# A change to a kernel

A Trainium2 kernel in raw Bass. Each change is traced through the code before it is run; then its result is given, and at the end why.

## The inputs

The reference program's inputs, by name, type and shape:

~~~text
L0_attn_x: float32 [2, 1024, 128]
L0_attn_Wq: float32 [128, 128]
L0_attn_Wk: float32 [128, 128]
L0_attn_Wv: float32 [128, 128]
L0_attn_Wbeta: float32 [128, 32]
L0_attn_bbeta: float32 [32]
L0_attn_Wo: float32 [128, 128]
L0_attn_bo: float32 [128]
L0_attn_ln_gamma: float32 [128]
L0_attn_ln_beta: float32 [128]
L0_ffn_router_w: float32 [8, 128]
L0_ffn_w1: float32 [8, 128, 512]
L0_ffn_w2: float32 [8, 512, 128]
L0_c: float32 [2, 128]
L0_wmod: float32 [128, 768]
~~~

## The kernel

This version passes the check below. Parts that the changes do not touch are left out, as marked.

~~~python
import numpy as np
import concourse.bass as bass
from concourse import mybir
from contextlib import ExitStack
F32 = mybir.dt.float32
BF16 = mybir.dt.bfloat16
U32 = mybir.dt.uint32
ALU = mybir.AluOpType
ACT = mybir.ActivationFunctionType
AX = mybir.AxisListType
P = 128
B, S, DM = 2, 1024, 128
H, DH, C = 16, 8, 2
HC = H * C
ROPE_HALF = DH // 2
NE, FF = 8, 512
TOPK = 2
# ... lines 18 to 22 left out
LOGIT_MAX = float(np.log(0.999 / 0.001))
TG = 4
GPB = S // (TG * P)
GROUPS = B * GPB
BLK = 32
BPT = P // BLK
# ... lines 29 to 36 left out
PW = HP * E1
NB = TG * BPT
GT = TG * P
RW = DM + 2
# ... lines 41 to 43 left out
ROWS = 12 * 512
# ... lines 45 to 59 left out
WALL = 3 * DM + HC
# ... lines 61 to 97 left out
class Event:
    def __init__(self, sem, per, ahead):
        self.sem, self.per, self.ahead = sem, per, per if ahead else 0
    def now(self, step, k=None):
        return step * self.per + (self.ahead + (self.per if k is None else k))
    def before(self, step, k=None):
        assert self.ahead
        return step * self.per + (self.per if k is None else k)
class Part:
    def __init__(self, g, step, lo, hi, banks):
        self.g, self.step, self.lo, self.hi = g, step, lo, hi
        self.n = hi - lo
        self.tiles = range(lo, hi)
        self.T_y, self.T_o, self.T_n, self.T_l, self.T_h = banks
        self.stats = 2 * (2 * lo + 1) if lo else 0
def program(nc, x_d, wall_d, wo_d, rows_d, rwt_d, w1_d, w2_d, ct_d, wmod_d, const_d, bo_d, out_d):
    x_v = x_d.rearrange("b (g t p) c -> (b g) p t c", t=TG, p=P)
    out_v = out_d.rearrange("b (g t p) c -> (b g) p t c", t=TG, p=P)
    disp_d = nc.dram_tensor("dispatched", [ROWS, RW], F32, kind="Internal").ap()
# ... lines 117 to 123 left out
    with ctx:
        def sb(name, shape, dt=F32):
            return ctx.enter_context(nc.sbuf_tensor(name, shape, dt))
        def sem(name):
            return ctx.enter_context(nc.semaphore(name))
        ahead_of = {"dve": [], "act": [], "pe": [], "pool": [], "sp": []}
        def event(name, per, ahead=None):
            e = Event(sem(name), per, ahead)
            if ahead:
                ahead_of[ahead].append(e)
            return e
# ... lines 135 to 141 left out
        ones_row = sb("ones_row", [1, P])
        vec_row = sb("vec_row", [1, ROWV])
        bias_row = sb("bias_row", [1, TG * HC])
        wall = sb("wall", [P, WALL])
# ... lines 146 to 153 left out
        modc = sb("modc", [P, 4, GROUPS])
# ... lines 155 to 158 left out
        gate_b = sb("gate_b", [P, B, GPB, DM])
# ... lines 160 to 164 left out
        def carver():
            at = [0]
# ... lines 167 to 184 left out
        n1 = carve(TG, DM)
        hT = sb("hT", [P, GT])
        h_keep = sb("h_keep", [P, GT])
        bo_col = sb("bo_col", [P, 1])
        raw = carve(TG, 3 * DM)
        zl = sb("zl", [P, TG, HC])
        ze = sb("ze", [P, TG, HC])
        rate = sb("rate", [P, TG, HC])
# ... lines 193 to 199 stand in the diff
        m3 = carve(TG, 2 * H, ROPE_HALF)
        m4 = carve(TG, 2 * H, ROPE_HALF)
# ... lines 202 to 213 left out
        state = carve(NB, 2, PW)
# ... lines 215 to 221 left out
        z3 = sb("z3", [P, TG, DM])
        x2 = sb("x2", [P, TG, DM])
# ... lines 224 to 230 stand in the diff
        ef = sb("ef", [P, TG, TOPK])
        oh = sb("oh", [P, TG, TOPK, NE])
        msk = sb("msk", [P, TG, NE], BF16)
        pre = sb("pre", [P, TG + 1, NE], BF16)
        rm = sb("rm", [P, TG, TOPK, NE])
# ... lines 236 to 242 stand in the diff
        dp = sb("dp", [P, TG])
        w0 = sb("w0", [P, TG])
# ... lines 245 to 247 left out
        xb = carve(2, CT, RW)
# ... lines 249 to 261 left out
        ps = ctx.enter_context(nc.psum_tensor("ps", [P, 8, 512], F32))
        S_ps = ps[:, 0:NHG, 0:P]
        D_ps = ps[:, 0:NHG, P:2 * P]
        T4 = ps[:, 4, :]
        T5 = ps[:, 5, :]
# ... lines 267 to 272 stand in the diff
        s_ms = sem("memsets")
        s_bo = sem("bo_in")
# ... lines 275 to 277 left out
        s_filled = sem("dram_filled")
# ... lines 279 to 289 left out
        keep_done = event("h_kept", 1)
        dec_done = event("decays_kept", 1)
# ... lines 292 to 297 left out
        hT_done = event("hT_done", 1)
        proj = event("proj_ps", TG)
        logits = event("decay_logits_ps", 1)
        raw_done = event("raw_done", TG)
# ... lines 302 to 310 left out
        rope_a = event("rope_dve", 2)
        rope_b = event("rope_pool", 2)
        rot_done = event("rot_done", 2)
# ... lines 314 to 333 left out
        st_done = event("state_done", 2 * NB, "dve")
        sbd_done = event("state_masked", TG)
        att_ps = event("attention_ps", TG, "pe")
# ... lines 337 to 341 left out
        o_ps = event("wo_ps", 1, "pe")
# ... lines 343 to 348 left out
        row_done = event("h2_rows", 2, "act")
        gh_done = event("gated_h2", 1)
# ... lines 351 to 358 left out
        slot_steps = event("slot_steps", 6, "dve")
        idx_done = event("slot_index", 1)
        dl_done = event("logit_gap", 1)
        de_done = event("gap_exp", 1)
        wrow_done = event("row_weights", 2)
        prow_done = event("row_ids", 1)
        pid_next = event("ids_next", 1)
        scat = event("dispatched_rows", 16 * TG * TOPK)
        rows_left = event("rows_left", 1, "sp")
        w1_in = [event(f"w1_in{u}", 16) for u in range(2)]
        w2_in = [event(f"w2_in{u}", 16) for u in range(2)]
        xb_in = [event(f"xb_in{u}", 16) for u in range(2)]
        s_lastx, s_lastT, s_lastT_sb = sem("last_in"), sem("last_T"), sem("last_T_sb")
# ... lines 372 to 382 left out
        s_yb = [sem(f"pairs_in{g}") for g in range(GROUPS)]
        s_ys, s_yg, s_yo = sem("pairs_sum"), sem("pairs_gated"), sem("out_ready")
        s_pys, s_pyg, s_pyo = sem("pool_pairs_sum"), sem("pool_pairs_gated"), sem("pool_out_ready")
        s_out = sem("out_written")
# ... lines 387 to 398 stand in the diff
            return a + 1 + (a > LAST_AT)
        def output_gate(g):
            return gate_b[:].rearrange("p b g c -> p (b g) c")[:, g:g + 1, :].to_broadcast([P, TG, DM])
# ... lines 402 to 408 left out
        def _(sp):
# ... lines 410 to 425 left out
            for n in range(12):
                sp.dma_start(disp_d[512 * n:512 * n + 512, :].rearrange("(p a) c -> p (a c)", a=4),
                              fill[:].rearrange("p a c -> p (a c)")).then_inc(s_filled, 16)
            for n in range(4):
                sp.dma_start(pair_d[1024 * n:1024 * n + 1024, :].rearrange("(p a) c -> p (a c)", a=8), zero[:]).then_inc(s_filled, 16)
            for g in range(GROUPS - 1):
                sp.wait_ge(scat.sem, scat.now(g))
                sp.sem_inc(rows_left.sem, 1)
            sp.wait_ge(scat.sem, scat.now(GROUPS - 1))
            def slots(e):
                return disp_d[bass.ds(e * CAP, CM), :].rearrange("(p a) c -> p (a c)", a=CT)
            sp.dma_start(xb[:, 0, :, :].rearrange("p a c -> p (a c)"), slots(0)).then_inc(xb_in[0].sem, 16)
            sp.dma_start(lastx[:], disp_d[0:NE * CAP, :].rearrange("(e s) c -> e s c", s=CAP)[:, CM, :]).then_inc(s_lastx, 16)
            sp.dma_start(xb[:, 1, :, :].rearrange("p a c -> p (a c)"), slots(1)).then_inc(xb_in[1].sem, 16)
# ... lines 440 to 472 left out
        def _(pool):
            g_ = nc.gpsimd
            g_.memset(half_neg[:], -0.5).then_inc(s_ms, 1)
            g_.memset(one_neg[:], -1.0).then_inc(s_ms, 1)
            g_.memset(ones_row[:], 1.0).then_inc(s_ms, 1)
            g_.memset(ones_col[:], 1.0).then_inc(s_ms, 1)
            g_.memset(ones_b[:], 1.0).then_inc(s_ms, 1)
            start_ahead(pool, "pool")
            pool.wait_ge(s_ms, 5)
            def inv_std(p, n):
                pool.wait_ge(stats_b.sem, stats_b.now(p.g, p.stats + (n + 1) * (2 * p.n + 1)))
# ... lines 484 to 501 stand in the diff
                return v[:, bass.ds(g, 1), :].rearrange("p g (t c) -> p (g t) c", c=DM)
            def rope_products(g):
                pool.wait_ge(raw_done.sem, raw_done.now(g))
                uv = raw[:, :, 0:2 * DM].rearrange("p t (h r d) -> p t h r d", r=2, d=ROPE_HALF)
                g_.tensor_tensor(m3[:], uv[:, :, :, 0, :], rope_table("sin", g), ALU.mult).then_inc(rope_b.sem, 1)
                g_.tensor_tensor(m4[:], uv[:, :, :, 1, :], rope_table("cos", g), ALU.mult).then_inc(rope_b.sem, 1)
# ... lines 508 to 512 left out
            def query_factors(g):
                pool.wait_ge(ex_done.sem, ex_done.now(g))
                g_.tensor_tensor(fq[:], ex[:, 0:TG * HC].unsqueeze(2).to_broadcast([P, TG * HC, NSUB]),
                                 K["qmask"].unsqueeze(1).to_broadcast([P, TG * HC, NSUB]), ALU.mult).then_inc(fq_done.sem, 1)
            def keys_decayed(g):
                pool.wait_ge(phi_done.sem, phi_done.now(g))
                for t in range(TG):
                    f = ex[:, (2 * TG + t) * HC:(2 * TG + t + 1) * HC].rearrange("p (h c) -> p h c", c=C)
                    g_.tensor_tensor(ks[:, t], phi[:, t, H:2 * H, :].unsqueeze(2).to_broadcast([P, H, C, DH]),
                                     f.unsqueeze(3).to_broadcast([P, H, C, DH]), ALU.mult).then_inc(ks_done.sem, 1)
            def mask_states(g, t):
                pool.wait_ge(st_done.sem, st_done.now(g, made(BPT * t + BPT - 1, 1)))
                if t >= 2:
                    pool.wait_ge(att_ps.sem, att_ps.now(g, t - 1))
                else:
                    pool.wait_ge(att_ps.sem, att_ps.before(g, TG - 1 + t))
                pairs = [P, BPT * 2, SW // PW, PW]
                g_.tensor_tensor(sbd[:, t % 2].rearrange("p j a (h w) -> p (j a) h w", w=PW),
                                 state[:, BPT * t:BPT * (t + 1)].rearrange("p j a w -> p (j a) w").unsqueeze(2).to_broadcast(pairs),
# ... lines 532 to 543 stand in the diff
                if more:
                    inv_std(whole(g), 0)
                    mask_states(n, 0)
# ... lines 547 to 560 stand in the diff
                pool.wait_ge(stats_a.sem, stats_a.now(0 if n == 0 else GROUPS - 1))
                g_.tensor_tensor(rstd[:, at], ve[:, at], half_neg[:, at], ALU.pow).then_inc(s_rstd, 1)
            pool.wait_ge(s_const, 16)
            rope_products(0)
            query_factors(0)
# ... lines 566 to 595 left out
        def _(act):
            a_ = nc.scalar
# ... lines 598 to 600 left out
            a_.activation(c_e[:], c_s[:], ACT.Exp, scale=-1.0).then_inc(s_ce, 1)
            def rows_of(v, g):
                return v[:, bass.ds(g, 1), :].rearrange("p g (t c) -> p (g t) c", c=DM)
            def normalised(g):
                act.wait_ge(s_shift, 2 if g else 1)
                at = bass.ds(g + 1, 1)
                for t in range(TG):
                    a_.activation(n1[:, t, :], rows_of(X, g)[:, t, :], ACT.Identity, bias=shift[:, at, t],
                                  scale=rstd[:, at, t]).then_inc(n1_done.sem, 1)
# ... lines 610 to 620 stand in the diff
                act.wait_ge(zexp.sem, zexp.now(g))
                a_.activation(rate[:], ze[:], ACT.Ln, bias=1.0).then_inc(rate_done.sem, 1)
            def factors(g):
                act.wait_ge(expo_ps.sem, expo_ps.now(g))
                for i in range(NSUB):
                    f = a_.activation(fk[:].rearrange("p t h i -> p (t h) i")[:, :, i], T5[:, i * TG * HC:(i + 1) * TG * HC],
# ... lines 627 to 635 stand in the diff
            def query_factors_T(g):
                act.wait_ge(tfq.sem, tfq.now(g))
                for j in range(HG):
                    f = a_.mul(fqx[:, :, :, j, :].rearrange("p t b s -> p (t b) s"),
                               T5.rearrange("p (n s) -> p n s", s=BLK), K["hmask"][:, j:j + 1])
                f.then_inc(fqx_done.sem, 1)
            def keys_T(g):
                act.wait_ge(tk.sem, tk.now(g))
                a_.copy(kT[:], T4).then_inc(kT_done.sem, 1)
# ... lines 645 to 655 left out
            def copy_scores(g, t):
# ... lines 657 to 659 left out
                else:
                    act.wait_ge(w_done.sem, w_done.before(g, TG - 1 + t))
                a_.copy(s_sb[:, t % 2], S_ps).then_inc(s_copied.sem, 1)
            def output_T(p):
                act.wait_ge(yT_ps.sem, yT_ps.now(p.step))
                a_.copy(yT[:, p.lo * P:p.hi * P], p.T_y[:, p.lo * P:p.hi * P]).then_inc(yT_done.sem, 1)
            def second_input(p):
                act.wait_ge(n2T.sem, n2T.now(p.step))
                at = bass.ds(p.g, 1)
# ... lines 669 to 710 stand in the diff
                    output_T(half_b)
                    pair_rows(half_a)
                    gap(half_a)
                    second_input(half_b)
                    pair_rows(half_b)
# ... lines 716 to 723 left out
            factors(0)
            feature_exp(0)
            query_factors_T(0)
            keys_T(0)
            values(0)
# ... lines 729 to 734 stand in the diff
            act.preload_act_table(ACT.Silu)
            for i in range(NE // 2):
                for u in range(2):
                    for k, (f, n) in enumerate(UPS):
                        c0, cn = NHALF[n]
                        act.wait_ge(up_ps[u].sem, up_ps[u].now(i, k + 1))
                        if k == 0:
                            act.wait_ge(r_ps[u].sem, r_ps[u].before(i))
                            act.wait_ge(last_done[u].sem, last_done[u].before(i))
                        a_.activation(hid[:, u, f, c0:c0 + cn], ps[:, k % 4, 0:cn], ACT.Silu).then_inc(hid_done[u].sem, 1)
        @block.vector
        def _(dve):
# ... lines 747 to 756 left out
            def layernorm(src, at, done, first, lo=0, hi=TG, ready=None):
# ... lines 758 to 761 left out
                for t in range(lo, hi):
                    dve.wait_ge(done, first + (t - lo + 1))
                    apart(dve)
                    v_.bn_aggr(mv[:, at, t, :], st6[:, at, t, :]).then_inc(done, 1)
                dve.wait_ge(done, first + 2 * (hi - lo))
                v_.tensor_scalar(ve[:, at, lo:hi], mv[:, at, lo:hi, 1], LN_EPS, None, ALU.add).then_inc(done, 1)
# ... lines 768 to 772 left out
            def shifts(n, lo, hi):
                dve.wait_ge(s_rstd, n)
# ... lines 775 to 781 stand in the diff
                uv = raw[:, :, 0:2 * DM].rearrange("p t (h r d) -> p t h r d", r=2, d=ROPE_HALF)
                v_.tensor_tensor(m1[:], uv[:, :, :, 0, :], rope_table("cos", g), ALU.mult).then_inc(rope_a.sem, 1)
                v_.tensor_tensor(m2[:], uv[:, :, :, 1, :], rope_table("sin", g), ALU.mult).then_inc(rope_a.sem, 1)
            def block_rates(g):
# ... lines 786 to 799 stand in the diff
                                        rot[:].rearrange("p t h d -> p (t h d)"), ALU.min, ALU.max).then_inc(phi_done.sem, 1)
            def decayed_queries(g):
                dve.wait_ge(phi_done.sem, phi_done.now(g))
                dve.wait_ge(ex_done.sem, ex_done.now(g))
                for t in range(TG):
                    f = ex[:, (TG + t) * HC:(TG + t + 1) * HC].rearrange("p (h c) -> p h c", c=C)
                    v_.tensor_tensor(qi[:, t], phi[:, t, 0:H, :].unsqueeze(2).to_broadcast([P, H, C, DH]),
                                     f.unsqueeze(3).to_broadcast([P, H, C, DH]), ALU.mult).then_inc(qi_done.sem, 1)
# ... lines 808 to 816 left out
            def states(g, t, first=False):
                dve.wait_ge(u_ps.sem, u_ps.now(g, t + 1))
                for j in range(BPT):
                    n = BPT * t + j
                    for a in range(2):
                        if n:
                            dve.wait_ge(st_done.sem, st_done.now(g, made(n, a)))
                        elif first:
                            dve.wait_ge(s_state0, 1)
                            dve.wait_ge(dec_done.sem, dec_done.now(g))
                        else:
                            dve.wait_ge(carry_done.sem, carry_done.now(g - 1))
                            dve.wait_ge(dec_done.sem, dec_done.now(g))
# ... lines 830 to 836 stand in the diff
                if t >= 2:
                    dve.wait_ge(att_ps.sem, att_ps.now(g, t - 1))
                else:
                    dve.wait_ge(att_ps.sem, att_ps.before(g, TG - 1 + t))
                v_.scalar_tensor_tensor(wts[:, t % 2].rearrange("p (a h) t -> p a (h t)", a=NHG), s_sb[:, t % 2], 0.0,
                                        D_ps, ALU.max, ALU.mult).then_inc(w_done.sem, 1)
            def normed(g, t):
                dve.wait_ge(att_ps.sem, att_ps.now(g, t + 1))
                ov_ = O_ps.rearrange("p (h e) -> p h e", e=E1)
                v_.tensor_scalar(den[:, t, :], ov_[:, :, DH], DEN_EPS, None, ALU.add).then_inc(den_done.sem, 1)
                dve.wait_ge(den_done.sem, den_done.now(g, t + 1))
                v_.reciprocal(rden[:, t, :], den[:, t, :]).then_inc(rden_done.sem, 1)
                dve.wait_ge(rden_done.sem, rden_done.now(g, t + 1))
                v_.tensor_tensor(y[:, t], ov_[:, :, 0:DH], rden[:, t, :].unsqueeze(2).to_broadcast([P, H, DH]), ALU.mult).then_inc(y_done.sem, 1)
# ... lines 851 to 868 left out
            def choice(p):
                at = slice(p.lo, p.hi)
# ... lines 871 to 894 left out
            def slot(p):
                at = slice(p.lo, p.hi)
                dve.wait_ge(rk_ps.sem, rk_ps.now(p.step))
                rkv = p.T_l[:, 64:64 + TG * NE].rearrange("p (t e) -> p t e", e=NE)
                for k in range(TOPK):
                    f = v_.tensor_tensor(rm[:, at, k, :], oh[:, at, k, :], rkv[:, at], ALU.mult)
                f.then_inc(slot_steps.sem, 1)
                dve.wait_ge(slot_steps.sem, slot_steps.now(p.step, 1))
                v_.tensor_reduce(rk[:, at], rm[:, at], AX.X, ALU.add).then_inc(slot_steps.sem, 1)
                dve.wait_ge(slot_steps.sem, slot_steps.now(p.step, 2))
# ... lines 905 to 912 stand in the diff
                v_.tensor_scalar(dp[:, at], de[:, at], 1.0, None, ALU.add).then_inc(slot_steps.sem, 1)
# ... lines 914 to 949 stand in the diff
                    second_statistics(whole(g))
                    gated(n, 1)
# ... lines 952 to 963 stand in the diff
                    second_statistics(half_a)
                    second_norm(half_a)
                    normed(g, 3)
                    choice(half_a)
                    own_norm(half_b)
# ... lines 969 to 1008 left out
            v_.tensor_copy(pid[:], K["pid"].rearrange("p (t k) -> p t k", k=TOPK)).then_inc(s_trib, 1)
# ... lines 1010 to 1014 left out
            for b in range(B):
                v_.tensor_copy(mod_b[:, b], ps[:, 2 + 4 * b:4 + 4 * b, :].rearrange("p w n -> p (w n)")[:, 0:6 * DM]).then_inc(s_gate, 1)
            features(0)
            decayed_queries(0)
            queries_T(0)
            factors_T(0)
            states(0, 0, first=True)
# ... lines 1022 to 1027 stand in the diff
            v_.tensor_scalar(gates[:], gv, -1.0, 0.25, ALU.mult, ALU.max).then_inc(s_gate, 1)
            dve.wait_ge(s_gate, 4)
            v_.tensor_tensor(gabs[:], gates[:], gv, ALU.max).then_inc(s_gate, 1)
            dve.wait_ge(s_gate, 5)
            for n in range(2):
                v_.scalar_tensor_tensor(gates[:, :, n, :], gsign[:, :, n, :], -1.0, gabs[:, :, n, :], ALU.add, ALU.mult).then_inc(s_gate, 1)
# ... lines 1034 to 1074 left out
            def last_out(u, i):
                at = i * 2 + u
# ... lines 1077 to 1108 left out
        def _(pe):
            mm = nc.tensor.matmul
# ... lines 1111 to 1113 left out
            mm(ps[:, 1, 0:ROWV], ones_row[:], vec_row[:], start=True, stop=True).then_inc(s_vecp, 1)
# ... lines 1115 to 1121 left out
            def tr(out, in_, **kw):
                return nc.tensor.transpose(out, in_, ident[0:in_.shape[0], 0:in_.shape[0]])
# ... lines 1124 to 1145 stand in the diff
                rv = rate[:].rearrange("p t h -> p (t h)")
                mm(T4[:, 448:448 + BPT], rv, K["blk"], start=True, stop=True).then_inc(sum_ps.sem, 1)
                for i in range(NSUB):
                    f = mm(T5[:, i * TG * HC:(i + 1) * TG * HC], K["gk"][:, i * P:(i + 1) * P], rv, start=True, stop=True)
                f.then_inc(expo_ps.sem, 1)
                pe.wait_ge(sums_done.sem, sums_done.now(g))
                for i, n in enumerate(("own", "cq", "ck")):
                    mm(T4[:, i * TG * HC:(i + 1) * TG * HC], K[n], rv, start=True, stop=True)
                mm(T4[:, 3 * TG * HC:3 * TG * HC + TG * 2 * BPT], K["spread"], sums[:].rearrange("p a b -> p (a b)"),
                   start=True, stop=True).then_inc(expo_ps.sem, 1)
# ... lines 1156 to 1183 left out
            def attention(g, t):
# ... lines 1185 to 1194 left out
                for h in range(H):
                    for j in range(BPT):
                        r = slice(j * BLK, (j + 1) * BLK)
                        f = mm(O_ps[r, h * E1:(h + 1) * E1], wts[r, t % 2, h, :], v1[r, t, h, :], start=False, stop=True,
                               skip_group_check=True, tile_position=(j * BLK, j * BLK))
                f.then_inc(att_ps.sem, 1)
# ... lines 1201 to 1206 stand in the diff
                    pe.wait_ge(vx_done.sem, vx_done.now(g))
                    pe.wait_ge(ks_done.sem, ks_done.now(g))
# ... lines 1209 to 1214 left out
            def scores(g, t):
                pe.wait_ge(w_done.sem, w_done.now(g, t) if t else w_done.before(g))
                apart(pe)
                def head_groups(w, j, st, mv_, **kw):
                    at = w * P
                    for hg in range(NHG):
                        r = slice(hg * 32, hg * 32 + 32)
                        f = mm(ps[j * BLK:(j + 1) * BLK, hg, at:at + P], st(r), mv_(r),
                               skip_group_check=True, tile_position=(hg * 32, j * BLK), **kw)
# ... lines 1224 to 1236 left out
            def output_T(p):
                pe.wait_ge(y_done.sem, y_done.now(p.g, p.hi))
                for t in p.tiles:
                    f = tr(p.T_y[:, t * P:(t + 1) * P], y[:, t].rearrange("p h d -> p (h d)"))
                f.then_inc(yT_ps.sem, 1)
# ... lines 1242 to 1248 left out
            def out_project(p):
                pe.wait_ge(yT_done.sem, yT_done.now(p.step))
                for t in p.tiles:
                    f = mm(p.T_o[:, t * P:(t + 1) * P], yT[:, t * P:(t + 1) * P], wo[:], start=False, stop=True,
                           skip_group_check=True)
# ... lines 1254 to 1267 left out
            def ranks(p):
                pe.wait_ge(lg_done.sem, lg_done.now(p.step))
                pe.wait_ge(pre_done.sem, pre_done.now(p.g, p.hi + 1))
                rk_o = p.T_l[:, 64 + p.lo * NE:64 + p.hi * NE]
# ... lines 1272 to 1289 stand in the diff
                    attention(g, 3)
                    key_T(n)
                    input_back(whole(g))
                    output_T(whole(g))
                    out_project(whole(g))
# ... lines 1295 to 1297 left out
                    pe.wait_ge(qiT_done.sem, qiT_done.now(n))
                    scores(n, 1)
# ... lines 1300 to 1309 stand in the diff
                    out_project(half_a)
                    attention(g, 2)
                    attention(g, 3)
                    second_T(half_a)
                    input_back(half_b)
                    output_T(half_b)
                    route(half_a)
                    out_project(half_b)
                    ranks(half_a)
                    second_T(half_b)
                    route(half_b)
# ... lines 1321 to 1328 stand in the diff
                f = mm(ps[:, 3 + 4 * b, 0:256], c_rep[:, b, :], wmod[:, 512:768], start=True, stop=True)
            f.then_inc(s_modb, 1)
            pe.wait_ge(s_small, 32)
            pe.wait_ge(s_trib, 4)
            exponents(0)
# ... lines 1334 to 1336 left out
            pe.wait_ge(s_gate, 2)
            adds(0, 0, first=True)
# ... lines 1339 to 1344 stand in the diff
            def slots_T(u, i):
                pe.wait_ge(xb_in[u].sem, xb_in[u].now(i))
                if u:
                    pe.wait_ge(bT_done[0].sem, bT_done[0].now(i))
                else:
                    pe.wait_ge(bT_done[1].sem, bT_done[1].before(i))
# ... lines 1351 to 1433 left out
~~~

## The check

Each version is built for the chip and then run in the instruction-level simulator with its race detector on. The run must end, and the outputs must be finite and agree with the reference within bounds. A version can fail by a data race, a semaphore race, a deadlock, NaN or inf, wrong values, a read of memory that it has not written, or a refusal by the build. The simulator fills memory that was never written with NaN and refuses most reads of bytes that still belong to an earlier tile.

## Change 1, to the kernel above

~~~diff
--- before.py
+++ after.py
@@ -193,7 +193,7 @@
         sums = sb("sums", [P, TG * 2, BPT])
         fk = sb("fk", [P, TG, HC, NSUB])
         ex = sb("ex", [P, 3 * TG * HC])
-        dec = sb("dec", [P, TG * 2 * BPT])
+        dec = sb("dec", [P, 2, TG * 2 * BPT])
         fq = sb("fq", [P, TG * HC, NSUB])
         m1 = carve(TG, 2 * H, ROPE_HALF)
         m2 = carve(TG, 2 * H, ROPE_HALF)
@@ -224,7 +224,7 @@
         n2 = sb("n2", [P, TG, DM])
         h2T = sb("h2T", [P, GT])
         gh = sb("gh", [P, TG, DM])
-        row = sb("row", [P, TG, TOPK, RW])
+        row = sb("row", [P, 2, TG, TOPK, RW])
         lg = sb("lg", [P, TG, NE])
         mx = sb("mx", [P, TG, NE])
         ix = sb("ix", [P, TG, NE], U32)
@@ -236,7 +236,7 @@
         rk = sb("rk", [P, TG, TOPK])
         ov = sb("ov", [P, TG, TOPK])
         sl = sb("sl", [P, TG, TOPK])
-        idx = sb("idx", [P, TG, TOPK], U32)
+        idx = sb("idx", [P, 2, TG, TOPK], U32)
         pid = sb("pid", [P, TG, TOPK])
         dl = sb("dl", [P, TG])
         de = sb("de", [P, TG])
@@ -267,6 +267,8 @@
         T6 = ps[:, 6, :]
         T7 = ps[:, 7, :]
         O_ps = ps[:, 6, 0:H * E1]
+        Z_ps = ps[:, 6, 256:256 + TG * HC]
+        T7_top = ps[:, 7, 256:512]
         U_ps = ps[:, 7, 0:2 * BPT * PW].rearrange("p (a j w) -> p a j w", a=2, w=PW)
         s_const, s_wall, s_vec, s_c, s_wmod = sem("const_in"), sem("wall_in"), sem("vec_in"), sem("c_in"), sem("wmod_in")
         s_small = sem("small_weights_in")
@@ -387,12 +389,14 @@
         def made(n, a):
             return 2 * (n - 1) + a + 1
         def whole(g):
-            return Part(g, g, 0, TG, (T6, T7, T4, T4, T5))
+            return Part(g, g, 0, TG, (T6, T7, T4, T7_top, T4))
         half_a = Part(GROUPS - 1, GROUPS - 1, 0, TG // 2, (T4, T5, T4, T4, T5))
         half_b = Part(GROUPS - 1, GROUPS, TG // 2, TG, (T6, T7, T6, T6, T7))
         def rope_table(name, g):
             v = K[name].rearrange("p (g t d) -> p g t d", g=GROUPS, t=TG)[:, bass.ds(g, 1), :, :]
             return v.rearrange("p g t d -> p (g t) d").unsqueeze(2).to_broadcast([P, TG, 2 * H, ROPE_HALF])
+        def proj_bank(g, t):
+            return ps[:, 5 - t % 2 if g else 4 + t % 2, :]
         def row_bank(u, a):
             return ps[:, 6 + (u * CT + a) % 2, :]
         def rows_made(a):
@@ -484,18 +488,19 @@
                 g_.tensor_tensor(rstd[:, 0, p.lo:p.hi], ve[:, 0, p.lo:p.hi], half_neg[:, 0, p.lo:p.hi], ALU.pow).then_inc(rstd_done.sem, 1)
             def gated_rows(p):
                 pool.wait_ge(row_done.sem, row_done.now(p.step, 1))
-                g_.tensor_tensor(gh[:, p.lo:p.hi], row[:, p.lo:p.hi, 0, 0:DM], group_table(gate_b, p.g, p.n), ALU.mult).then_inc(gh_done.sem, 1)
-            def dispatch(p):
-                pool.wait_ge(s_filled, 16 * 16)
-                pool.wait_ge(row_done.sem, row_done.now(p.step))
-                pool.wait_ge(idx_done.sem, idx_done.now(p.step))
-                pool.wait_ge(wrow_done.sem, wrow_done.now(p.step))
-                pool.wait_ge(prow_done.sem, prow_done.now(p.step))
+                g_.tensor_tensor(gh[:, p.lo:p.hi], row[:, p.g % 2, p.lo:p.hi, 0, 0:DM], group_table(gate_b, p.g, p.n), ALU.mult).then_inc(gh_done.sem, 1)
+            def dispatch(p, lo, hi):
+                if lo == p.lo:
+                    pool.wait_ge(s_filled, 16 * 16)
+                    pool.wait_ge(row_done.sem, row_done.now(p.step))
+                    pool.wait_ge(idx_done.sem, idx_done.now(p.step))
+                    pool.wait_ge(wrow_done.sem, wrow_done.now(p.step))
+                    pool.wait_ge(prow_done.sem, prow_done.now(p.step))
                 apart(pool)
-                for t in p.tiles:
+                for t in range(lo, hi):
                     for k in range(TOPK):
-                        pool.indirect_dma_start(disp_d, bass.IndirectOffsetOnAxis(ap=idx[:, t, k:k + 1], axis=0),
-                                                row[:, t, k, :], None, bounds_check=ROWS - 1, oob_is_err=False).then_inc(scat.sem, 16)
+                        pool.indirect_dma_start(disp_d, bass.IndirectOffsetOnAxis(ap=idx[:, p.g % 2, t, k:k + 1], axis=0),
+                                                row[:, p.g % 2, t, k, :], None, bounds_check=ROWS - 1, oob_is_err=False).then_inc(scat.sem, 16)
             def group_table(v, g, tiles=TG):
                 return v[:].rearrange("p b g c -> p (b g) c")[:, bass.ds(g, 1), :].to_broadcast([P, tiles, DM])
             def rows_of(v, g):
@@ -532,12 +537,16 @@
                                  K["smask"].rearrange("p (h w) -> p h w", w=PW).unsqueeze(1).to_broadcast(pairs), ALU.mult).then_inc(sbd_done.sem, 1)
             def pool_body(g, more):
                 n = g + 1
+                if more:
+                    if g:
+                        dispatch(whole(g - 1), 0, 3)
+                    rope_products(n)
+                    if g:
+                        dispatch(whole(g - 1), 3, TG)
+                    query_factors(n)
                 mask_states(g, 2)
-                if more:
-                    rope_products(n)
                 mask_states(g, 3)
                 if more:
-                    query_factors(n)
                     pool.wait_ge(u_ps.sem, u_ps.now(g))
                     keys_decayed(n)
                     residual_bias(n)
@@ -547,14 +556,17 @@
                     inv_std(whole(g), 1)
                     mask_states(n, 1)
                     gated_rows(whole(g))
-                    dispatch(whole(g))
                 else:
                     inv_std(half_a, 0)
                     inv_std(half_a, 1)
+                    pool.wait_ge(att_ps.sem, att_ps.now(g))
+                    dispatch(whole(g - 1), 0, 2)
                     inv_std(half_b, 0)
+                    dispatch(whole(g - 1), 2, 3)
                     inv_std(half_b, 1)
-                    dispatch(half_a)
-                    dispatch(half_b)
+                    dispatch(whole(g - 1), 3, TG)
+                    dispatch(half_a, half_a.lo, half_a.hi)
+                    dispatch(half_b, half_b.lo, half_b.hi)
                     gated_rows(half_a)
                     gated_rows(half_b)
             for n, at in enumerate((slice(1, 2), slice(2, GROUPS + 1))):
@@ -610,11 +622,13 @@
             def layer_input(g):
                 act.wait_ge(n1T.sem, n1T.now(g))
                 act.wait_ge(s_modc_sb, 3)
-                a_.activation(hT[:], T4, ACT.Identity, bias=modc[:, 0, bass.ds(g, 1)], scale=modc[:, 1, bass.ds(g, 1)]).then_inc(hT_done.sem, 1)
+                if g:
+                    act.wait_ge(keep_done.sem, keep_done.now(g - 1))
+                a_.activation(hT[:], T5 if g else T4, ACT.Identity, bias=modc[:, 0, bass.ds(g, 1)], scale=modc[:, 1, bass.ds(g, 1)]).then_inc(hT_done.sem, 1)
             def projections(g):
                 for t in range(TG):
                     act.wait_ge(proj.sem, proj.now(g, t + 1))
-                    a_.copy(raw[:, t, :], ps[:, 4 + t % 2, 0:3 * DM]).then_inc(raw_done.sem, 1)
+                    a_.copy(raw[:, t, :], proj_bank(g, t)[:, 0:3 * DM]).then_inc(raw_done.sem, 1)
             def softplus(g):
                 act.wait_ge(zclamp.sem, zclamp.now(g))
                 a_.activation(ze[:], zl[:], ACT.Exp, scale=-1.0).then_inc(zexp.sem, 1)
@@ -627,9 +641,9 @@
                                       ACT.Exp, bias=K["kbias"][:, i:i + 1])
                 f.then_inc(fk_done.sem, 1)
                 a_.activation(ex[:], T4[:, 0:3 * TG * HC], ACT.Exp, scale=-1.0).then_inc(ex_done.sem, 1)
-                if g:
-                    act.wait_ge(st_done.sem, st_done.now(g - 1))
-                a_.activation(dec[:], T4[:, 3 * TG * HC:3 * TG * HC + TG * 2 * BPT], ACT.Exp, scale=-1.0).then_inc(dec_done.sem, 1)
+                if g >= 2:
+                    act.wait_ge(st_done.sem, st_done.now(g - 2))
+                a_.activation(dec[:, g % 2], T4[:, 3 * TG * HC:3 * TG * HC + TG * 2 * BPT], ACT.Exp, scale=-1.0).then_inc(dec_done.sem, 1)
             def feature_exp(g):
                 act.wait_ge(rot_done.sem, rot_done.now(g))
                 a_.activation(rexp[:], rot[:], ACT.Exp, bias=one_neg[:]).then_inc(rexp_done.sem, 1)
@@ -669,42 +683,46 @@
                 a_.activation(h2T[:, p.lo * P:p.hi * P], p.T_n[:, p.lo * P:p.hi * P], ACT.Identity, bias=modc[:, 2, at], scale=modc[:, 3, at]).then_inc(h2T_done.sem, 1)
             def pair_rows(p):
                 act.wait_ge(h2_ps.sem, h2_ps.now(p.step))
-                act.wait_ge(rows_left.sem, rows_left.before(p.g))
+                if p.g >= 2:
+                    act.wait_ge(rows_left.sem, rows_left.before(p.g - 1))
                 for k in range(TOPK):
-                    a_.copy(row[:, p.lo:p.hi, k, 0:DM], p.T_h.rearrange("p (t c) -> p t c", c=DM)[:, p.lo:p.hi]).then_inc(row_done.sem, 1)
+                    a_.copy(row[:, p.g % 2, p.lo:p.hi, k, 0:DM], p.T_h.rearrange("p (t c) -> p t c", c=DM)[:, p.lo:p.hi]).then_inc(row_done.sem, 1)
             def gap(p):
                 act.wait_ge(dl_done.sem, dl_done.now(p.step))
                 a_.activation(de[:, p.lo:p.hi], dl[:, p.lo:p.hi], ACT.Exp).then_inc(de_done.sem, 1)
+            def kept_input(g):
+                act.wait_ge(hT_done.sem, hT_done.now(g))
+                a_.activation(h_keep[:], hT[:], ACT.Identity, bias=bo_col[:], scale=1.0).then_inc(keep_done.sem, 1)
             def act_body(g, more):
                 n = g + 1
+                m = g + 2
                 if more:
-                    normalised(n)
-                act.wait_ge(o_ps.sem, o_ps.before(g))
-                act.wait_ge(hT_done.sem, hT_done.now(g))
-                a_.activation(h_keep[:], hT[:], ACT.Identity, bias=bo_col[:], scale=1.0).then_inc(keep_done.sem, 1)
-                if more:
-                    act.wait_ge(keep_done.sem, keep_done.now(g))
-                    layer_input(n)
+                    projections(n)
+                    factors(n)
                 copy_scores(g, 2)
                 if more:
-                    softplus(n)
-                    projections(n)
+                    feature_exp(n)
                 copy_scores(g, 3)
                 if more:
-                    factors(n)
-                    feature_exp(n)
+                    if m < GROUPS:
+                        normalised(m)
                     query_factors_T(n)
                     keys_T(n)
+                    output_T(whole(g))
                     act.wait_ge(att_ps.sem, att_ps.now(g))
                     values(n)
-                if more:
-                    output_T(whole(g))
+                    act.wait_ge(o_ps.sem, o_ps.now(g))
+                    kept_input(n)
                     queries_T(n)
                     copy_scores(n, 0)
                     copy_scores(n, 1)
                     second_input(whole(g))
+                    if m < GROUPS:
+                        layer_input(m)
                     pair_rows(whole(g))
                     gap(whole(g))
+                    if m < GROUPS:
+                        softplus(m)
                 else:
                     output_T(half_a)
                     second_input(half_a)
@@ -729,6 +747,10 @@
             queries_T(0)
             copy_scores(0, 0)
             copy_scores(0, 1)
+            normalised(1)
+            kept_input(0)
+            layer_input(1)
+            softplus(1)
             for g in range(GROUPS - 1):
                 act_body(g, True)
             act_body(GROUPS - 1, False)
@@ -775,7 +797,7 @@
                 v_.scalar_tensor_tensor(shift[:, lo:hi], mv[:, lo:hi, :, 0], -1.0, rstd[:, lo:hi], ALU.mult, ALU.mult).then_inc(s_shift, 1)
             def clipped_logits(g):
                 dve.wait_ge(logits.sem, logits.now(g))
-                v_.tensor_scalar(zl[:].rearrange("p t h -> p (t h)"), T5[:, 0:TG * HC], -LOGIT_MAX, LOGIT_MAX,
+                v_.tensor_scalar(zl[:].rearrange("p t h -> p (t h)"), Z_ps if g else T5[:, 0:TG * HC], -LOGIT_MAX, LOGIT_MAX,
                                  ALU.max, ALU.min).then_inc(zclamp.sem, 1)
             def rope_products(g):
                 dve.wait_ge(raw_done.sem, raw_done.now(g))
@@ -786,14 +808,16 @@
                 dve.wait_ge(sum_ps.sem, sum_ps.now(g))
                 v_.tensor_tensor(sums[:], T4[:, 448:448 + BPT].unsqueeze(1).to_broadcast([P, TG * 2, BPT]),
                                  K["tile_half"].rearrange("p (a b) -> p a b", b=BPT), ALU.mult).then_inc(sums_done.sem, 1)
-            def rotated(g):
+            def rotated(g, parts=(0, 1)):
                 rv = rot[:].rearrange("p t h (r d) -> p t h r d", d=ROPE_HALF)
-                dve.wait_ge(rope_a.sem, rope_a.now(g))
                 flat = lambda m: m[:].rearrange("p t h d -> p (t h) d")
                 rv = rv.rearrange("p t h r d -> p (t h) r d")
-                v_.scalar_tensor_tensor(rv[:, :, 0, :], flat(m1), 1.0, flat(m2), ALU.add, ALU.subtract).then_inc(rot_done.sem, 1)
-                dve.wait_ge(rope_b.sem, rope_b.now(g))
-                v_.scalar_tensor_tensor(rv[:, :, 1, :], flat(m3), 1.0, flat(m4), ALU.add, ALU.add).then_inc(rot_done.sem, 1)
+                if 0 in parts:
+                    dve.wait_ge(rope_a.sem, rope_a.now(g))
+                    v_.scalar_tensor_tensor(rv[:, :, 0, :], flat(m1), 1.0, flat(m2), ALU.add, ALU.subtract).then_inc(rot_done.sem, 1)
+                if 1 in parts:
+                    dve.wait_ge(rope_b.sem, rope_b.now(g))
+                    v_.scalar_tensor_tensor(rv[:, :, 1, :], flat(m3), 1.0, flat(m4), ALU.add, ALU.add).then_inc(rot_done.sem, 1)
             def features(g):
                 dve.wait_ge(rexp_done.sem, rexp_done.now(g))
                 v_.scalar_tensor_tensor(phi[:].rearrange("p t h d -> p (t h d)"), rexp[:].rearrange("p t h d -> p (t h d)"), 1.0,
@@ -830,7 +854,7 @@
                         if n == NB - 1 and a == 0:
                             dve.wait_ge(sbd_done.sem, sbd_done.now(g, 1))
                         at = (2 * t + a) * BPT + j
-                        v_.scalar_tensor_tensor(state[:, (n + 1) % NB, a, :], state[:, n, a, :], dec[:, at:at + 1],
+                        v_.scalar_tensor_tensor(state[:, (n + 1) % NB, a, :], state[:, n, a, :], dec[:, g % 2, at:at + 1],
                                                 U_ps[:, a, j, :], ALU.mult, ALU.add).then_inc(st_done.sem, 1)
             def gated(g, t):
                 dve.wait_ge(s_copied.sem, s_copied.now(g, t + 1))
@@ -905,8 +929,9 @@
                 v_.tensor_scalar(ov[:, at], rk[:, at], float(CAP), 1e6, ALU.is_ge, ALU.mult).then_inc(slot_steps.sem, 1)
                 v_.scalar_tensor_tensor(sl[:, at], ef[:, at], float(CAP), rk[:, at], ALU.mult, ALU.add).then_inc(slot_steps.sem, 1)
                 dve.wait_ge(slot_steps.sem, slot_steps.now(p.step, 4))
-                dve.wait_ge(rows_left.sem, rows_left.before(p.g))
-                v_.tensor_tensor(idx[:, at], sl[:, at], ov[:, at], ALU.add).then_inc(idx_done.sem, 1)
+                if p.g >= 2:
+                    dve.wait_ge(rows_left.sem, rows_left.before(p.g - 1))
+                v_.tensor_tensor(idx[:, p.g % 2, at], sl[:, at], ov[:, at], ALU.add).then_inc(idx_done.sem, 1)
             def weights(p):
                 at = slice(p.lo, p.hi)
                 dve.wait_ge(de_done.sem, de_done.now(p.step))
@@ -914,36 +939,39 @@
                 dve.wait_ge(slot_steps.sem, slot_steps.now(p.step, 5))
                 v_.reciprocal(w0[:, at], dp[:, at]).then_inc(slot_steps.sem, 1)
                 dve.wait_ge(slot_steps.sem, slot_steps.now(p.step, 6))
-                v_.tensor_copy(row[:, at, 0, DM + 1], w0[:, at]).then_inc(wrow_done.sem, 1)
-                v_.tensor_tensor(row[:, at, 1, DM + 1], w0[:, at], de[:, at], ALU.mult).then_inc(wrow_done.sem, 1)
-                v_.tensor_copy(row[:, at, :, DM:DM + 1].bitcast(U32).rearrange("p t k o -> p t (k o)"), pid[:, at]).then_inc(prow_done.sem, 1)
+                v_.tensor_copy(row[:, p.g % 2, at, 0, DM + 1], w0[:, at]).then_inc(wrow_done.sem, 1)
+                v_.tensor_tensor(row[:, p.g % 2, at, 1, DM + 1], w0[:, at], de[:, at], ALU.mult).then_inc(wrow_done.sem, 1)
+                v_.tensor_copy(row[:, p.g % 2, at, :, DM:DM + 1].bitcast(U32).rearrange("p t k o -> p t (k o)"), pid[:, at]).then_inc(prow_done.sem, 1)
             def residual(p):
                 dve.wait_ge(gh_done.sem, gh_done.now(p.step))
                 x_ = rows_of(X, p.g)[:, p.lo:p.hi, :]
                 v_.tensor_tensor(x_, x2[:, p.lo:p.hi, :], gh[:, p.lo:p.hi, :], ALU.add).then_inc(base_done.sem, 1)
             def dve_body(g, more):
-                n = g + 1
+                n, m = g + 1, g + 2
                 normed(g, 0)
+                if more:
+                    rope_products(n)
+                    block_rates(n)
+                    rotated(n, (0,))
+                if g:
+                    residual(whole(g - 1))
                 states(g, 2)
+                if more:
+                    rotated(n, (1,))
                 gated(g, 2)
-                if more:
-                    clipped_logits(n)
-                    rope_products(n)
                 normed(g, 1)
                 states(g, 3)
                 if more:
-                    block_rates(n)
-                    rotated(n)
+                    features(n)
+                    decayed_queries(n)
                 gated(g, 3)
                 if more:
                     dve.wait_ge(st_done.sem, st_done.now(g))
                     v_.tensor_scalar(state[:, 0], state[:, 0], K["keep"][:, bass.ds(n, 1)], None, ALU.mult).then_inc(carry_done.sem, 1)
-                    features(n)
                     normed(g, 2)
                     queries_T(n)
-                    decayed_queries(n)
+                    normed(g, 3)
                     factors_T(n)
-                    normed(g, 3)
                     own_norm(whole(g))
                     gated(n, 0)
                     states(n, 0)
@@ -952,12 +980,13 @@
                     states(n, 1)
                     second_norm(whole(g))
                     choice(whole(g))
+                    if m < GROUPS:
+                        clipped_logits(m)
                     slot(whole(g))
                     weights(whole(g))
                     dve.wait_ge(prow_done.sem, prow_done.now(g))
                     v_.tensor_scalar(pid[:], pid[:], float(TG * TOPK), None, ALU.add).then_inc(pid_next.sem, 1)
                     dve.wait_ge(pid_next.sem, pid_next.now(g))
-                    residual(whole(g))
                 else:
                     own_norm(half_a)
                     normed(g, 2)
@@ -1022,6 +1051,7 @@
             gated(0, 0)
             states(0, 1)
             gated(0, 1)
+            clipped_logits(1)
             dve.wait_ge(s_gate, 2)
             gv = mod_b[:].rearrange("p b (j c) -> p b j c", c=DM)[:, :, 2:6:3, :]
             v_.tensor_scalar(gsign[:], gv, 0.0, 2.0, ALU.is_ge, ALU.mult).then_inc(s_gate, 1)
@@ -1124,22 +1154,25 @@
             def norm_T(g):
                 for t in range(TG):
                     pe.wait_ge(n1_done.sem, n1_done.now(g, t + 1))
-                    f = tr(T4[:, t * P:(t + 1) * P], n1[:, t, :])
+                    f = tr((T5 if g else T4)[:, t * P:(t + 1) * P], n1[:, t, :])
                 f.then_inc(n1T.sem, 1)
-            def logit_bias():
-                mm(T5[:, 0:TG * HC], ones_row[:], bias_row[:], start=True, stop=False, skip_group_check=True)
-            def project(g):
+            def logit_bias(g):
+                mm(Z_ps if g else T5[:, 0:TG * HC], ones_row[:], bias_row[:], start=True, stop=False, skip_group_check=True)
+            def decay_logits(g):
                 pe.wait_ge(hT_done.sem, hT_done.now(g))
                 for t in range(TG):
-                    f = mm(T5[:, t * HC:(t + 1) * HC], hT[:, t * P:(t + 1) * P], wall[:, 3 * DM:WALL], start=False, stop=True,
+                    f = mm((Z_ps if g else T5)[:, t * HC:(t + 1) * HC], hT[:, t * P:(t + 1) * P], wall[:, 3 * DM:WALL], start=False, stop=True,
                            skip_group_check=True)
                 f.then_inc(logits.sem, 1)
-                for t in range(TG):
+            def project(g, lo, hi):
+                for t in range(lo, hi):
                     if t >= 2:
                         pe.wait_ge(raw_done.sem, raw_done.now(g, t - 1))
-                    elif t:
+                    elif t and g == 0:
                         pe.wait_ge(zclamp.sem, zclamp.now(g))
-                    mm(ps[:, 4 + t % 2, 0:3 * DM], hT[:, t * P:(t + 1) * P], wall[:, 0:3 * DM], start=True, stop=True).then_inc(proj.sem, 1)
+                    elif t and g >= 2:
+                        pe.wait_ge(row_done.sem, row_done.now(g - 2))
+                    mm(proj_bank(g, t)[:, 0:3 * DM], hT[:, t * P:(t + 1) * P], wall[:, 0:3 * DM], start=True, stop=True).then_inc(proj.sem, 1)
             def exponents(g):
                 pe.wait_ge(raw_done.sem, raw_done.now(g))
                 pe.wait_ge(rate_done.sem, rate_done.now(g))
@@ -1201,6 +1234,8 @@
             def adds(g, t, first=False):
                 if t:
                     pe.wait_ge(st_done.sem, st_done.now(g, 2 * t * BPT))
+                    if t == 2 and g:
+                        pe.wait_ge(slot_steps.sem, slot_steps.before(g, 1))
                 else:
                     if not first:
                         pe.wait_ge(z3_done.sem, z3_done.now(g - 1))
@@ -1272,18 +1307,13 @@
                 mm(rk_o, tri_b[:], msk[:, p.lo:p.hi].rearrange("p t e -> p (t e)"), start=True, stop=False)
                 mm(rk_o, ones_b[:], pre[:, p.lo:p.hi, :].rearrange("p t e -> p (t e)"), start=False, stop=True).then_inc(rk_ps.sem, 1)
             def pe_body(g, more):
-                n = g + 1
+                n, m = g + 1, g + 2
+                if more:
+                    project(n, 1, TG)
+                    exponents(n)
                 tile_ahead(g, 2)
-                if more:
-                    pe.wait_ge(slot_steps.sem, slot_steps.before(g))
-                    pe.wait_ge(row_done.sem, row_done.before(g))
-                    norm_T(n)
-                    logit_bias()
-                    project(n)
                 attention(g, 1)
                 tile_ahead(g, 3)
-                if more:
-                    exponents(n)
                 if more:
                     attention(g, 2)
                     query_T(n)
@@ -1300,10 +1330,15 @@
                     adds(n, 1)
                     attention(n, 0)
                     second_T(whole(g))
+                    if m < GROUPS:
+                        norm_T(m)
                     route(whole(g))
+                    if m < GROUPS:
+                        logit_bias(m)
+                        decay_logits(m)
+                        project(m, 0, 1)
                     ranks(whole(g))
                 else:
-                    pe.wait_ge(slot_steps.sem, slot_steps.before(g))
                     pe.wait_ge(row_done.sem, row_done.before(g))
                     input_back(half_a)
                     output_T(half_a)
@@ -1321,8 +1356,9 @@
                     ranks(half_b)
             norm_T(0)
             pe.wait_ge(s_biasrow, 1)
-            logit_bias()
-            project(0)
+            logit_bias(0)
+            decay_logits(0)
+            project(0, 0, TG)
             pe.wait_ge(s_crep, 1)
             for b in range(B):
                 mm(ps[:, 2 + 4 * b, :], c_rep[:, b, :], wmod[:, 0:512], start=True, stop=True)
@@ -1339,6 +1375,10 @@
             scores(0, 0)
             tile_ahead(0, 1)
             attention(0, 0)
+            norm_T(1)
+            logit_bias(1)
+            decay_logits(1)
+            project(1, 0, 1)
             for g in range(GROUPS - 1):
                 pe_body(g, True)
             pe_body(GROUPS - 1, False)
~~~

### Trace

1. Diff, in order.
- `dec`, `row`, `idx` gain a two-deep axis indexed by group parity.
- `Z_ps` = bank 6, columns 256:384; `T7_top` = bank 7, columns 256:512; `whole` now has T_l = `T7_top`, T_h = `T4`; `proj_bank` uses banks 5/4 for g > 0.
- Pool: `dispatch(p, lo, hi)` is split and moved one body later; `rope_products`, `query_factors` go earlier.
- ACT: `layer_input` reads T5 and waits `keep_done`; `dec` waits g-2; `pair_rows` waits `rows_left.before(p.g - 1)` only for p.g >= 2; the body is reordered around m = g + 2.
- DVE: `rotated` split, `idx` wait loosened, `residual` moved into the next body, `clipped_logits(m)` early.
- PE: `project` split, `decay_logits` new, `adds` waits on `slot_steps` at t == 2, prologue runs ahead for group 1.

2. Sizes. GROUPS = 2 * (1024 / 512) = 4. `row` grows by 4*2*130*4 = 4160 bytes per partition; `dec` and `idx` grow by little. The space total cannot be formed.

3. Bank 6: does PE write `Z_ps` while DVE reads `O_ps`? `logit_bias(m)` and `decay_logits(m)` follow `attention(n, 0)` on PE. DVE reads O of (n, 0) in `normed(n, 0)`, after `clipped_logits(m)`, whose wait is `logits.now(m)`. The next bank 6 write is `attention(n, 1)`, behind `exponents(m)`, which waits `rate_done(m)`, hence `zclamp(m)`. The start flag clears has-written bits of bank 6, but the O sum is complete by then; the Trainium skill says only bits, not data, are cleared. Closed.

4. Banks 4 and 5. `route` writes T_h = T4 after `second_input` has read T_n = T4 (h2T feeds it). `project(n, 1, TG)` writes bank 4 at t = 1 under `row_done.now(g - 2)` with its g = n: for n = 2 that is group 0, whose `pair_rows` read T4 last. `norm_T(m)` uses T5; `project(m, 0, 1)` comes after `hT_done(m)`, set by the ACT read of T5. At t = 2 `raw_done` of t = 0 is awaited. Closed on the printed lines.

5. Bank 7. `adds(g, 2)` waits `slot_steps.before(g, 1)` = 6g + 1: ahead 6, plus 6(g-1), plus the step-1 increment of group g-1, after DVE's read of ranks. `route(g)` follows `second_T(g)`, whose input DVE makes after `states(n, 1)` has read U_ps. Closed.

6. hT, h_keep, rate. `layer_input(m)` waits `keep_done.now(m - 1)` and `n1T(m)`; PE sets the latter after `project(n, 3)`. `kept_input(n)` waits `o_ps.now(g)`, so `input_back(g)` is over. `softplus(m)` waits `zclamp(m)`, after `exponents(n)` on PE. Closed.

7. Deadlock? PE `decay_logits(m)` needs ACT `layer_input(m)`, which needs `norm_T(m)`, issued before `route(g)`. ACT `gap(g)` needs DVE `choice(g)`, before `clipped_logits(m)`. DVE `slot(g)` needs `ranks(g)`, after `project(m, 0, 1)`, which needs only hT. `residual(g - 1)` needs `gh_done(g - 1)`, from the end of the previous Pool body. In the last body Pool waits all of `att_ps(3)` after both half_a `inv_std` calls, which are what DVE needs before `normed(3, 3)`. `normalised(1)` in the ACT prologue needs `s_shift` 2; the call that makes it is left out, so nothing is concluded there.

8. `row` and `idx` reuse. `rows_left` starts at 1; `before(p.g - 1)` = p.g. For group 2 the wait is 2, so SP has counted group 0; for group 3 it is 3, groups 0 and 1. Parities 0 and 1 match, if each SP increment really means that group.

9. What does SP count? `scat` has per = 16*4*2 = 128. SP runs `sp.wait_ge(scat.sem, scat.now(g))` at 128, 256, 384, then 512. All 32 indirect DMAs raise this one semaphore. Can increments of group 1 arrive before the wait for 128 is met? `dispatch(whole(0))` is issued in `pool_body(1)`, `dispatch(whole(1))` in `pool_body(2)`. The second waits `s_filled`, `row_done(1)`, `idx_done(1)`, `wrow_done(1)`, `prow_done(1)`.

10. Follow each. `row_done(1)` comes from `pair_rows(whole(1))`; p.g = 1, so `if p.g >= 2` skips `rows_left`. `idx_done(1)` skips it likewise. `wrow_done(1)` and `prow_done(1)` depend on DVE arithmetic alone. The printed Pool work between has no wait on `scat` or `rows_left`, and the DVE wait for group 2 comes in `slot(whole(2))`, whose result is consumed only in `pool_body(3)`. So nothing makes group 0's scatters finish before group 1's are issued.

11. Before the change `pair_rows` of group 1 waited `rows_left.before(1)` = 2, so all of group 0 had landed before group 1's rows were made. That ordering is gone. The same holds for group 2 against the wait at 256: group 2 requires only group 0 finished.

12. Does Pool queue order save it? The Trainium skill's page on DMA says nothing orders DMAs across the 16 engines, and that two DMAs in flight sharing one semaphore can pass a wait early, because the later one's engine completions fill the count. With seven of group 0's DMAs landed (112) and 16 increments of one group 1 DMA, 128 is reached while group 0's eighth still reads `row` parity 0. SP then raises `rows_left`, and group 2 may write that buffer. The wait can thus be met by different increments. Elsewhere the code keeps separate semaphores per in-flight slot, as in `xb_in` and `s_yb`.

13. Within one group the eight DMAs share the count too, but only their total is awaited, which is harmless; half_a and half_b likewise meet only the final 512.

14. Weighing: banks and buffers traced close; the prologue's `s_shift` producer is unseen. The open fault is `scat` at 128 and 256, present as an ordering gap on every schedule, though time makes an actual overlap unlikely. Stale rows through `rows_left` would be its consequence, ranked second. A checker treating one software DMA queue as ordered would let it through. The forecast is a semaphore race on `scat`.

Verdict before the run: it fails with a semaphore race (chance of passing: 35 in 100).

### Result

The version failed with a semaphore race.

~~~text
SemaphoreRace: Pool (I-301) increments semaphore 207:dispatched_rows from 128 to 144 and is not ordered after SP (I-87)'s wait for it >= 128, which can be met by Pool (I-238) (incremented it to 16), Pool (I-241) (incremented it to 32), Pool (I-244) (incremented it to 48), Pool (I-247) (incremented it to 64), Pool (I-250) (incremented it to 80), Pool (I-253) (incremented it to 96), Pool (I-260) (incremented it to 112), Pool (I-263) (incremented it to 128) and also by Pool (I-241) (incremented it to 32), Pool (I-244) (incremented it to 48), Pool (I-247) (incremented it to 64), Pool (I-250) (incremented it to 80), Pool (I-253) (incremented it to 96), Pool (I-260) (incremented it to 112), Pool (I-263) (incremented it to 128) and this update: on hardware the wait may pass after either.
~~~

## Trying a fix

Steps 9 to 12 found this fault. The counted updates 16 to 128 are group 0's eight scatters; I-301, from 128 to 144, is group 1's first; I-87 is SP's wait. The repair can order each group's first scatter after SP's wait for the group before.

~~~diff
--- before.py
+++ after.py
@@ -492,4 +492,5 @@
             def dispatch(p, lo, hi):
                 if lo == p.lo:
+                    pool.wait_ge(rows_left.sem, rows_left.before(p.g))
                     pool.wait_ge(s_filled, 16 * 16)
                     pool.wait_ge(row_done.sem, row_done.now(p.step))
~~~

`rows_left.before(p.g)` is p.g + 1, so SP has passed its waits for every earlier group before Pool raises `scat` again: 2, 3 and 4 for groups 1, 2 and 3, and SP's three increments above the initial 1 reach 4. Both halves share the last value. The awaited scatters are already issued, so no cycle appears. No semaphore or space is added. The wider reordering may hide a second fault, partly in left-out lines. Chance of passing: 77 in 100.

The patched version passed the check.

The pass confirms that the added Pool wait closes the race and brings no deadlock; the patched version was not run on a chip. It cures the fault with the order that one count shared by all groups needs; separate semaphores for groups in flight would be the other way. Group 1 to 3 scatters, and the Pool work queued behind them, now wait until the previous group has landed, so scatters of two groups no longer overlap. The deeper `row` and `idx` still let ACT and DVE prepare the next group meanwhile.

## Why change 1 failed

The message and the Trainium skill's DMA page give one rule: a count shared by DMAs in flight can be filled by the later one. In the passing kernel `act.wait_ge(rows_left.sem, rows_left.before(p.g))` in `pair_rows`, and the like wait before `idx`, kept a group's scatters behind SP's wait for the group before.

A chip can be harmed: the skill reports stale data on trn2 from this arithmetic. Here an early `rows_left` would let group 2 overwrite data in `row` that a group 0 scatter has still to read (not run).

The trace in hindsight. The forecast before the first run was right, by the real cause; steps 9 to 12 decided it. Step 10 is false where it says that `wrow_done(1)` and `prow_done(1)` "depend on DVE arithmetic alone": `weights` first waits `de_done`, which ACT raises in `gap`. Since `gap` waits only `dl_done`, and neither `scat` nor `rows_left`, the step's conclusion stands. Step 12's rule holds, but its example is false: on this path all 16 engines post an increment for each DMA, and each increment lands only after that engine's earlier writes, so all 16 increments of a group 1 DMA cannot land while group 0's eighth is unfinished. The count is filled by engines that run ahead while another lags. Step 13 is false where it says that `half_a` and `half_b` meet only the final 512: nothing orders their scatters after SP's wait at 384, so they can fill that count too. Step 14's "time makes an actual overlap unlikely" is a guess that nothing printed supports. Step 10 does not mention `apart(pool)`, whose body is left out; the message settles that it does not order group 1's first scatter after SP's wait. Step 7 leaves the `s_shift` producer open, and the passing run of the patched version shows no deadlock there. The gaps at 256 and at 384, the second of which step 14 leaves out, are the same arithmetic, but the message names only 128; the patched version's wait covers all three. The early `rows_left` that step 14 ranks second has the same root and goes with it.

To carry over. When a buffer fed to DMAs is doubled and its reuse wait is loosened by one group, check whether the completion semaphore is still counted across groups: either two groups in flight get separate semaphores, or the later group's DMAs are issued only after the earlier group's wait has passed or after all the increments that it counts have arrived. The same order is needed wherever a separate semaphore is reused.
